# A change to a kernel

A Trainium2 kernel in raw Bass. Each change is traced through the code before it is run; then its result is given, and at the end why.

## The inputs

The reference program's inputs, by name, type and shape:

~~~text
L0_attn_x: float32 [8, 256, 128]
L0_attn_wq: float32 [1024, 128]
L0_attn_w_kv_down: float32 [64, 128]
L0_attn_w_k_up: float32 [1024, 64]
L0_attn_w_v_up: float32 [1024, 64]
L0_attn_wo: float32 [128, 1024]
L0_ffn_gate_w: float32 [128, 8]
L0_ffn_gate_b: float32 [8]
L0_ffn_w1: float32 [8, 128, 512]
L0_ffn_b1: float32 [8, 512]
L0_ffn_w2: float32 [8, 512, 128]
L0_ffn_b2: float32 [8, 128]
~~~

## The kernel

This version passes the check below. Parts that the changes do not touch are left out, as marked.

~~~python
from contextlib import ExitStack
import numpy as np
import concourse.bass as bass
from concourse import mybir
F32 = mybir.dt.float32
F32R = mybir.dt.float32r
BF16 = mybir.dt.bfloat16
I32 = mybir.dt.int32
U32 = mybir.dt.uint32
ALU = mybir.AluOpType
ACT = mybir.ActivationFunctionType
X_AXIS = mybir.AxisListType.X
P = 128
B, S, C = 8, 256, 128
NT = B * S // P
TPB = S // P
H, HD = 16, 64
HALF = HD // 2
LAT = 64
NG = 4
HPG = H // NG
NP = H // 2
NI = 2 * NG
E, FF = 8, 512
FB = FF // P
TOP_K = 2
NR = NT + E - 2
B1W = E * FF // P
BW = B1W + E * C // P
LN_EPS = 1e-5
NEG = -1e30
SW = P + S
def host_constants():
    f = np.float32
    inv = (f(1.0) / f(10000.0) ** (np.arange(0, HD, 2, dtype=f) / f(HD))).astype(f)
    ang = np.arange(S, dtype=f)[None, :] * np.tile(inv, HPG)[:, None]
# ... lines 37 to 49 left out
def wait(eng, s, v):
    if not isinstance(v, int) or v > 0:
        eng.wait_ge(s, v)
def build(nc, x, wqT, w_down, w_downT, w_kupT, w_vup, woT, gate_w, gate_b, w1, b1, w2, b2,
          c_rot, c_ident, c_mask, c_before, c_expert, c_excl, c_incl, c_tile, out):
    with ExitStack() as ctx:
        def sb(name, shape, dt=F32):
            return ctx.enter_context(nc.sbuf_tensor(name, shape, dt))
        def sem(name):
            return ctx.enter_context(nc.semaphore(name))
        bank = [ctx.enter_context(nc.psum_tensor(f"bank{i}", [P, 512], F32)) for i in range(8)]
        s_bank, t_bank, j_bank, o_bank, y_bank = bank[0:2], bank[2:4], bank[4:6], bank[6], bank[7]
        sorted_x = nc.dram_tensor("sorted_x", [NR * P, C], F32).ap()
        sorted_g = nc.dram_tensor("sorted_g", [NR * P, C], F32).ap()
        ident = sb("ident", [P, P])
        mask = sb("mask", [P, SW])
        x_sb = sb("x_sb", [P, NT, C])
        xn = sb("xn", [P, NT, C])
        gate = xn
        xnT_h = sb("xnT_h", [P, NT * P], F32R)
        xnT_l = sb("xnT_l", [P, NT * P], F32R)
        rot = sb("rot", [P, 2, 2 * S])
# ... lines 72 to 76 left out
        lat_all = sb("lat_all", [P, 2, NT, LAT], F32R)
# ... lines 78 to 83 left out
        b2_sb = sb("b2_sb", [3, E * C], BF16)
        rot_out = sb("rot_out", [P, 2, 2, 2 * S])
        staged = sb("staged", [P, 2, 2, 2, S])
        qk_sb = sb("qk_sb", [P, 2, NP, S])
        masked = sb("masked", [P, 2, SW])
        negmax = sb("negmax", [P, 2, 2])
        rowsum = sb("rowsum", [P, 2, 2])
        rden = sb("rden", [P, 2, 2])
        pexp = sb("pexp", [P, 2, SW])
        probs = sb("probs", [P, 2, SW])
        probsT = sb("probsT", [P, 2, 2, SW], F32R)
        lat = sb("lat", [P, 2, 2, 3 * LAT], F32R)
        ctxT = sb("ctxT", [P, NP, S])
        y_keep = sb("y_keep", [P, 4, C])
        gated = sb("gated", [P, 2, C])
        res = sb("res", [P, 2, C])
        def start_tensors():
            with ExitStack() as ph:
                t = {}
                for name, shape, dt in (
                        ("wq_in", [P, H * HD], F32), ("wdn", [LAT, C], F32), ("wdnT", [C, LAT], F32),
                        ("wdnT_h", [C, LAT], F32R), ("wdnT_l", [C, LAT], F32R),
                        ("wkup", [LAT, H * HD], F32), ("wv_sb", [P, NP, LAT], F32), ("wo_sb", [P, NP, C], F32),
                        ("gw", [C, E], F32), ("gw_h", [C, E], F32R), ("gw_l", [C, E], F32R), ("gb", [P, E], F32),
                        ("cex", [P, NT, E], F32), ("cexcl", [P, E, E], F32), ("cincl", [P, E, E], F32),
                        ("ctile", [1, NR, E], F32), ("cbef", [P, P], F32), ("cbef16", [P, P], BF16),
                        ("halfneg", [P, NT], F32), ("zeros", [P, C], F32),
                        ("st6", [P, NT, 6], F32), ("mv", [P, NT, 2], F32), ("veps", [P, NT], F32),
                        ("rstd", [P, NT], F32), ("lg", [P, NT, E], F32), ("top", [P, NT, E], F32),
                        ("topi", [P, NT, E], U32), ("topf", [P, NT, 2], F32), ("estar", [P, NT], F32),
                        ("hot", [P, NT, E], F32), ("hot16", [P, NT, E], BF16), ("cnt_i", [P, E], I32),
                        ("tiles_i", [P, E], I32), ("tiles_f", [P, E], F32), ("prod", [P, 2, E, E], F32),
                        ("excl", [P, E], F32), ("incl", [P, E], F32), ("base", [P, E], F32),
                        ("rank", [P, NT, E], F32), ("rank2", [P, NT, E], F32), ("posf", [P, NT], F32),
                        ("cmp", [1, NR, E], F32), ("tef", [1, NR], F32),
                        ("bias_in", [P, BW], F32), ("bias_rest", [P, 2, BW], F32), ("bias_parts", [P, 3, BW], BF16)):
                    t[name] = ph.enter_context(nc.sbuf_tensor(name, shape, dt))
                return t
        T = start_tensors()
# ... lines 123 to 163 left out
        proj_done = sem("proj_done")
        rope_done = sem("rope_done")
        staged_ready = sem("staged_ready")
# ... lines 167 to 170 left out
        rden_ready = sem("rden_ready")
        probs_ready = sem("probs_ready")
# ... lines 173 to 175 left out
        pv_done = sem("pv_done")
        ctx_ready = sem("ctx_ready")
        lat_ready = sem("lat_ready")
        y_done = sem("y_done")
        y_read = sem("y_read")
        res_ready = sem("res_ready")
        out_done = sem("out_done")
# ... lines 183 to 191 left out
        e_done = sem("e_done")
        z_ready = sem("z_ready")
        g_ready = sem("g_ready")
        g_out = sem("g_out")
        g_in = sem("g_in")
        NC_IN = 7
        rows = (slice(0, P), slice(P, SW))
        def program(eng, start, body, experts):
            start()
            body(0, False)
            experts()
            body(1, False)
            with eng.Fori(2, B - 1) as b:
                body(b, False)
            body(B - 1, True)
        def over_tile_pairs(eng, pair):
            pair(0)
            with eng.Fori(1, NR // 2) as m:
                pair(2 * m)
        def early(b):
            return isinstance(b, int) and b < 2
        block = ctx.enter_context(nc.Block())
        @block.sync
        def _(sp):
            def place(b, g):
                sp.wait_ge(staged_ready, NI * b + 2 * g + 2)
                sp.sem_inc(store_turn, 1)
                wait(sp, scores_done, H * b + HPG * (g + 1) - H)
                for hh in range(HPG):
                    for half in range(2):
                        to = HD * (hh % 2) + HALF * half
                        sp.dma_start(qk_sb[to:to + HALF, :, 2 * g + hh // 2, :],
                                     staged[HALF * hh:HALF * (hh + 1), g % 2, half]).then_inc(qk_in[g], 16)
            def start():
                sp.sem_inc(out_done, 16)
                xv = x.rearrange("b (n p) c -> p (b n) c", p=P)
                def rows_in(q):
                    n = slice(q * NT // 4, (q + 1) * NT // 4)
                    sp.dma_start(x_sb[:, n, :], xv[:, n, :]).then_inc(x_in[q], 16)
                rows_in(0)
                sp.dma_start(T["wdn"][:], w_down).then_inc(wk_in, 16)
                sp.dma_start(T["wkup"][:], w_kupT).then_inc(wk_in, 16)
                sp.dma_start(T["wq_in"][:], wqT).then_inc(wq_in, 16)
                sp.dma_start(ident[:], c_ident).then_inc(id_in, 16)
                sp.dma_start(rot[:], c_rot).then_inc(m_in, 16)
                for q in range(1, 4):
                    rows_in(q)
# ... lines 239 to 257 left out
                for i in range(3):
                    sp.dma_start(b1_sb[i:i + 1, :].rearrange("a (p f) -> a p f", f=B1W),
                                 T["bias_parts"][:, i, 0:B1W]).then_inc(fb_spread, 16)
                    sp.dma_start(b2_sb[i:i + 1, :].rearrange("a (p f) -> a p f", p=P),
                                 T["bias_parts"][:, i, B1W:BW]).then_inc(fb_spread, 16)
            def store(b):
                ov = out.rearrange("b (n p) c -> b p n c", p=P)[bass.ds(b, 1)].rearrange("a p n c -> (a p) n c")
                sp.dma_start(ov, res[:]).then_inc(out_done, 16)
            def body(b, last):
                if not last:
                    for g in range(NG):
                        place(b + 1, g)
                if not early(b):
                    sp.wait_ge(res_ready, b - 1)
                    sp.sem_inc(store_turn, 1)
                    store(b)
                if last:
                    for k in range(2):
                        sp.wait_ge(res_ready, B - 1 + k)
                        store(k)
            def experts():
                sp.wait_ge(scattered, 16 * NT)
                def pair(j):
                    for i in range(2):
                        wait(sp, xsT_done, j + i - 1)
                        sp.dma_start(xs[:, i, :], sorted_x[bass.ds((j + i) * P, P), :]).then_inc(xs_in[i], 16)
                over_tile_pairs(sp, pair)
                for q in range(2):
                    n = slice(q * NR // 2, (q + 1) * NR // 2)
                    sp.wait_ge(g_ready, q + 1)
                    sp.dma_start(sorted_g.rearrange("(j p) c -> p j c", p=P)[:, n, :], z[:, n, :]).then_inc(g_out, 16)
            program(sp, start, body, experts)
            sp.wait_ge(out_done, 16 * B + 16)
        @block.gpsimd
        def _(pool):
            def rotated(b, n):
                pool.wait_ge(rope_done, NI * b + n + 1)
                g = n // 2
                if g >= 2:
                    pool.wait_ge(qk_in[g - 2], 128 * b + 128)
                else:
                    wait(pool, qk_in[g + 2], 128 * b)
                pool.tensor_tensor(staged[:, g % 2, :, n % 2, :], rot_out[:, n % 2, :, 0:S], rot_out[:, n % 2, :, S:2 * S],
                                   op=ALU.add).then_inc(staged_ready, 1)
            def scale(b, h):
                pool.wait_ge(rden_ready, H * b + h + 1)
                wait(pool, probsT_done, H * b + h - 1)
                pool.sem_inc(scale_turn, 1)
                for i, c in enumerate(rows):
                    m = pool.tensor_scalar(probs[:, h % 2, c], pexp[:, h % 2, c], rden[:, h % 2, i:i + 1], 1.0,
                                           ALU.mult, ALU.mult)
                m.then_inc(probs_ready, 1)
            def scatter(n):
                if n == 0:
                    pool.wait_ge(zero_out, 16)
                    pool.wait_ge(pos_ready, 1)
                pool.indirect_dma_start(
                    out=sorted_x, out_offset=bass.IndirectOffsetOnAxis(ap=pos[:, n:n + 1], axis=0),
                    in_=xn[:, n, :], in_offset=None).then_inc(scattered, 16)
            def gather(n):
                if n == 0:
                    pool.wait_ge(scattered, 16 * NT)
                    pool.wait_ge(g_out, 32)
                pool.indirect_dma_start(
                    out=gate[:, n, :], out_offset=None, in_=sorted_g,
                    in_offset=bass.IndirectOffsetOnAxis(ap=pos[:, n:n + 1], axis=0)).then_inc(g_in, 16)
            def start():
                pool.memset(T["zeros"][:], 0.0).then_inc(zero_ready, 1)
                pool.memset(mask[:, P:2 * P], 0.0)
                pool.memset(lat[:].bitcast(F32), 0.0)
                pool.memset(T["halfneg"][:], -0.5).then_inc(zero_ready, 1)
                pool.wait_ge(zero_ready, 2)
                for q in range(4):
                    n = slice(q * NT // 4, (q + 1) * NT // 4)
                    pool.wait_ge(var_ready, q + 1)
                    pool.tensor_tensor(T["rstd"][:, n], T["veps"][:, n], T["halfneg"][:, n],
                                       op=ALU.pow).then_inc(rstd_ready, 1)
                    if q < 2:
                        for n in (2 * q, 2 * q + 1):
                            rotated(0, n)
                for n in range(4, NI):
                    rotated(0, n)
            def body(b, last):
                for h in range(H):
                    if not early(b):
                        if h + 1 < H:
                            scale(b, h + 1)
                        elif not last:
                            scale(b + 1, 0)
                    elif h == H - 1 and b == 1:
                        scale(2, 0)
                    if h % 2 == 0 and h > 0 and not last:
                        rotated(b + 1, h // 2 - 1)
                    if early(b) and h >= 4:
                        for n in ((2 * h - 8, 2 * h - 7) if h < 8 else (h,)):
                            (scatter, gather)[b](n)
                if not last:
                    rotated(b + 1, NI - 1)
            program(pool, start, body, lambda: None)
        @block.vector
        def _(dve):
            step = [0]
            def then(ins):
                step[0] += 1
                ins.then_inc(dve_step, 1)
                dve.wait_ge(dve_step, step[0])
            def rotate(b, n):
                dve.wait_ge(proj_done, NI * b + n + 1)
                wait(dve, staged_ready, NI * b + n - 1)
                for r in range(2):
                    m = dve.tensor_tensor(rot_out[:, n % 2, r, :], j_bank[n % 2][:], rot[:, r, :], op=ALU.mult)
                m.then_inc(rope_done, 1)
            def row_max(b, h):
                for i, c in enumerate(rows):
                    t = dve.tensor_tensor_reduce(masked[:, h % 2, c], s_bank[h % 2][:, c], mask[:, c], -1.0, -NEG * 1e8,
                                                 ALU.add, ALU.min, negmax[:, h % 2, i:i + 1])
                t.then_inc(masked_ready, 1)
            def denominators(b, h, ahead=True):
                dve.wait_ge(exp_done, H * b + h + 1)
                if ahead:
                    dve.wait_ge(scores_done, H * b + h + 3)
                dve.reciprocal(rden[:, h % 2, :], rowsum[:, h % 2, :]).then_inc(rden_ready, 1)
            def scale(b, h):
                dve.wait_ge(rden_ready, H * b + h + 1)
                wait(dve, probsT_done, H * b + h - 1)
                for i, c in enumerate(rows):
                    m = dve.tensor_scalar(probs[:, h % 2, c], pexp[:, h % 2, c], rden[:, h % 2, i:i + 1], None, ALU.mult)
                m.then_inc(probs_ready, 1)
            def probs_low(b, h):
                dve.wait_ge(probsT_high, H * b + h + 1)
                dve.tensor_tensor(probsT[:, h % 2, 1, :], t_bank[h % 2][:, 0:SW], probsT[:, h % 2, 0, :].bitcast(F32),
                                  op=ALU.subtract).then_inc(probsT_ready, 1)
            def stats(q):
                dve.wait_ge(x_in[q], 16)
                n4 = range(q * NT // 4, (q + 1) * NT // 4)
                for n in n4:
                    last = dve.bn_stats(T["st6"][:, n, :], x_sb[:, n, :])
                then(last)
                for n in n4:
                    last = dve.bn_aggr(T["mv"][:, n, :], T["st6"][:, n, :])
                then(last)
                n = slice(q * NT // 4, (q + 1) * NT // 4)
                dve.tensor_scalar(T["veps"][:, n], T["mv"][:, n, 1], LN_EPS, None, ALU.add).then_inc(var_ready, 1)
            def normalise(q):
                dve.wait_ge(rstd_ready, q + 1)
                for n in range(q * NT // 4, (q + 1) * NT // 4):
                    dve.tensor_scalar(xn[:, n, :], x_sb[:, n, :], T["mv"][:, n, 0:1], T["rstd"][:, n:n + 1],
                                      ALU.subtract, ALU.mult).then_inc(xn_ready, 1)
            def turned_low(q):
                dve.wait_ge(xT_high, q + 1)
                c = slice(q * 512, (q + 1) * 512)
                dve.tensor_tensor(xnT_l[:, c], bank[q][:], xnT_h[:, c].bitcast(F32), op=ALU.subtract).then_inc(xT_low, 1)
# ... lines 410 to 427 left out
            def route_place():
# ... lines 429 to 446 left out
                then(dve.tensor_reduce(T["tef"][:], T["cmp"][:], X_AXIS, ALU.add))
                dve.tensor_scalar(tile_e[:], T["tef"][:], float(E - 1), None, ALU.min).then_inc(tile_ready, 1)
            def split_biases():
                parts, rest = T["bias_parts"], T["bias_rest"]
# ... lines 451 to 456 left out
            def start():
                def weight_low(n, lo, hi, whole, k):
                    dve.wait_ge(wsplit_high, n + 1)
                    dve.scalar_tensor_tensor(out=lo, in0=whole, scalar=k, in1=hi.bitcast(F32), op0=ALU.mult,
                                             op1=ALU.subtract).then_inc(wsplit_low, 1)
                dve.memset(ones16[:], 1.0).then_inc(hot_ready, 1)
                stats(0)
                normalise(0)
                weight_low(0, wq_l[:], wq_h[:], T["wq_in"][:], HD ** -0.5)
                for q in range(2):
                    dve.wait_ge(wk_high, q + 1)
                    c = slice(q * 512, (q + 1) * 512)
                    dve.tensor_tensor(wk_l[:, c], bank[4 + q][:], wk_h[:, c].bitcast(F32),
                                      op=ALU.subtract).then_inc(wk_low, 1)
                turned_low(0)
                dve.wait_ge(m_in, 48)
                for n in range(2):
                    rotate(0, n)
                for q in range(1, 4):
                    stats(q)
                    normalise(q)
                    for n in (2 * q, 2 * q + 1):
                        rotate(0, n)
                    turned_low(q)
                weight_low(1, T["wdnT_l"][:], T["wdnT_h"][:], T["wdnT"][:], 1.0)
                weight_low(2, T["gw_l"][:], T["gw_h"][:], T["gw"][:], 1.0)
                for q in range(2):
                    dve.wait_ge(lat_high, q + 1)
                    n = slice(q * NT // 2, (q + 1) * NT // 2)
                    dve.tensor_tensor(lat_all[:, 1, n, :], bank[2 + q][:].rearrange("p (n l) -> p n l", l=LAT),
                                      lat_all[:, 0, n, :].bitcast(F32), op=ALU.subtract).then_inc(lat_low, 1)
                dve.wait_ge(zero_ready, 2)
                for h in range(3):
                    dve.wait_ge(scores_done, h + 1)
                    if h == 2:
                        dve.wait_ge(exp_done, 1)
                    row_max(0, h)
                dve.wait_ge(c_in, 16 * NC_IN)
                dve.tensor_copy(T["cbef16"][:], T["cbef"][:]).then_inc(hot_ready, 1)
                denominators(0, 0, ahead=False)
                scale(0, 0)
            def body(b, last):
                for h in range(H):
                    if h + 1 < H:
                        denominators(b, h + 1, ahead=(h + 3 < H or not last))
                    elif not last:
                        denominators(b + 1, 0)
                    if h + 3 < H:
                        row_max(b, h + 3)
                    elif not last:
                        row_max(b + 1, h + 3 - H)
                    if early(b) and (h + 1 < H or b == 0):
                        scale(b + (h + 1) // H, (h + 1) % H)
                    if h == 0:
                        wait(dve, pv_done, H * b)
                        dve.tensor_copy(lat[:, :, :, LAT:2 * LAT],
                                        lat_all[:, :, bass.ds(2 * b, 2), :].bitcast(F32)).then_inc(lat_ready, 1)
                    probs_low(b, h)
                    if h % 2 == 0 and h > 0 and not last:
                        rotate(b + 1, h // 2 - 1)
                    if isinstance(b, int) and b == 0 and h < 4:
                        (route_top, route_index, split_biases, route_place)[h]()
                if not last:
                    rotate(b + 1, NI - 1)
                dve.wait_ge(y_done, b + 1)
                if early(b):
                    dve.tensor_copy(y_keep[:, 2 * b:2 * b + 2, :].rearrange("p n c -> p (n c)"),
                                    y_bank[:, 0:2 * C]).then_inc(y_read, 1)
                else:
                    dve.wait_ge(g_in, 16 * NT)
                    dve.wait_ge(out_done, 16 * b - 16)
                    dve.tensor_tensor(gated[:].rearrange("p n c -> p (n c)"), y_bank[:, 0:2 * C],
                                      gate[:, bass.ds(2 * b, 2), :].rearrange("p n c -> p (n c)"),
                                      op=ALU.mult).then_inc(y_read, 1)
                    dve.wait_ge(y_read, b + 1)
                    dve.tensor_tensor(res[:], gated[:], x_sb[:, bass.ds(2 * b, 2), :], op=ALU.add).then_inc(res_ready, 1)
                if last:
                    for k in range(2):
                        dve.tensor_tensor(y_keep[:, 2 * k:2 * k + 2, :], y_keep[:, 2 * k:2 * k + 2, :],
                                          gate[:, 2 * k:2 * k + 2, :], op=ALU.mult).then_inc(y_read, 1)
                        dve.wait_ge(y_read, B + k + 1)
                        dve.wait_ge(out_done, 16 * (B - 1 + k))
                        dve.tensor_tensor(res[:], y_keep[:, 2 * k:2 * k + 2, :], x_sb[:, 2 * k:2 * k + 2, :],
                                          op=ALU.add).then_inc(res_ready, 1)
            def experts():
                def pair(j):
                    dve.wait_ge(xsT_done, j + 2)
                    wait(dve, h_done, j)
                    dve.tensor_copy(xsT[:].rearrange("p i n -> p (i n)"), bank[0][:, 0:2 * P]).then_inc(xsT_ready, 2)
                    for i in range(2):
                        dve.wait_ge(hidT_done, j + i + 1)
                        wait(dve, e_done, j + i - 1)
                        dve.tensor_copy(hidT[:, i].rearrange("p k n -> p (k n)"), t_bank[i][:]).then_inc(hidT_ready, 1)
                    for i in range(2):
                        dve.wait_ge(e_done, j + i + 1)
                        dve.tensor_scalar(z[:, bass.ds(j + i, 1), :].rearrange("p a c -> p (a c)"), bank[6 + i][:, 0:C],
                                          float(TOP_K), None, ALU.mult).then_inc(z_ready, 1)
                over_tile_pairs(dve, pair)
            program(dve, start, body, experts)
        @block.scalar
        def _(act):
            def exponentials(b, h):
                act.wait_ge(masked_ready, H * b + h + 1)
                wait(act, probs_ready, H * b + h - 1)
                for i, c in enumerate(rows):
                    e = act.activation(pexp[:, h % 2, c], masked[:, h % 2, c], ACT.Exp, bias=negmax[:, h % 2, i:i + 1],
                                       scale=-1.0, accum_out=rowsum[:, h % 2, i:i + 1])
                e.then_inc(exp_done, 1)
            def probs_high(b, h):
                act.wait_ge(probsT_done, H * b + h + 1)
                wait(act, pv_done, H * b + h - 1)
                act.copy(probsT[:, h % 2, 0, :], t_bank[h % 2][:, 0:SW]).then_inc(probsT_high, 1)
            def ctx_out(b, p):
                act.wait_ge(pv_done, H * b + 2 * p + 2)
                if p == 0:
                    wait(act, y_done, b)
                act.copy(ctxT[:, p, :], o_bank[:, 0:S]).then_inc(ctx_ready, 1)
            def start():
                act.wait_ge(wq_in, 16)
                act.mul(wq_h[:], T["wq_in"][:], HD ** -0.5).then_inc(wsplit_high, 1)
                act.wait_ge(wk_done, 1)
                for q in range(2):
                    act.copy(wk_h[:, q * 512:(q + 1) * 512], bank[4 + q][:]).then_inc(wk_high, 1)
                for q in range(4):
                    act.wait_ge(xT_done, q + 1)
                    act.copy(xnT_h[:, q * 512:(q + 1) * 512], bank[q][:]).then_inc(xT_high, 1)
                act.wait_ge(w_in, 48)
                act.copy(T["wdnT_h"][:], T["wdnT"][:]).then_inc(wsplit_high, 1)
                act.wait_ge(c_in, 16 * NC_IN)
                act.copy(T["gw_h"][:], T["gw"][:]).then_inc(wsplit_high, 1)
                act.wait_ge(vo_done, 1)
                for q in range(2):
                    act.copy(vo_sb[:, 4 * q:4 * q + 4, :].rearrange("p n c -> p (n c)"), bank[6 + q][:]).then_inc(vo_ready, 1)
                for q in range(2):
                    act.wait_ge(lat_done, q + 1)
                    n = slice(q * NT // 2, (q + 1) * NT // 2)
                    act.copy(lat_all[:, 0, n, :], bank[2 + q][:].rearrange("p (n l) -> p n l", l=LAT)).then_inc(lat_high, 1)
                for h in range(2):
                    exponentials(0, h)
            def body(b, last):
                for h in range(H):
                    if h + 2 < H:
                        exponentials(b, h + 2)
                    elif not last:
                        exponentials(b + 1, h + 2 - H)
                    probs_high(b, h)
                    if h % 2 == 0 and h > 0:
                        ctx_out(b, h // 2 - 1)
                ctx_out(b, NP - 1)
            def experts():
                def pair(j):
                    for i in range(2):
                        act.wait_ge(h_done, j + i + 1)
                        wait(act, hidT_done, j + i - 1)
                        act.activation(hid[:, i, :], j_bank[i][:], ACT.Gelu).then_inc(hid_ready, 1)
                over_tile_pairs(act, pair)
                for q in range(2):
                    n = slice(q * NR // 2, (q + 1) * NR // 2)
                    act.wait_ge(z_ready, (q + 1) * NR // 2)
                    act.activation(z[:, n, :], z[:, n, :], ACT.Silu).then_inc(g_ready, 1)
            program(act, start, body, experts)
        @block.tensor
        def _(pe):
            def split_matmul(o, lhs, rhs, start=True, stop=True):
                (lh, ll), (rh, rl) = lhs, rhs
                pe.matmul(o, lh, rh, start=start, stop=False)
                pe.matmul(o, lh, rl, start=False, stop=False)
                return pe.matmul(o, ll, rh, start=False, stop=stop)
            def project(b, n):
                g, w = n // 2, ((wq_h, wq_l), (wk_h, wk_l))[n % 2]
                wait(pe, rope_done, NI * b + n - 1)
                for half in range(2):
                    c = slice((2 * g + half) * P, (2 * g + half + 1) * P)
                    m = split_matmul(j_bank[n % 2][:, half * S:(half + 1) * S], [v[:, c] for v in w],
                                     [v[:, bass.ds(b * S, S)] for v in (xnT_h, xnT_l)])
                m.then_inc(proj_done, 1)
            def scores(b, h):
                r, p = slice(HD * (h % 2), HD * (h % 2) + HD), h // 2
                if h % HPG == 0:
                    pe.wait_ge(qk_in[h // HPG], 128 * b + 128)
                wait(pe, masked_ready, H * b + h - 1)
                pe.matmul(s_bank[h % 2][:, 0:P], qk_sb[r, 0, p, 0:P], qk_sb[r, 1, p, 0:P], start=True, stop=True)
                pe.matmul(s_bank[h % 2][:, P:SW], qk_sb[r, 0, p, P:S], qk_sb[r, 1, p, :],
                          start=True, stop=True).then_inc(scores_done, 1)
            def turn(b, h):
                pe.wait_ge(probs_ready, H * b + h + 1)
                wait(pe, probsT_ready, H * b + h - 1)
                for k in range(3):
                    t = pe.transpose(t_bank[h % 2][:, k * P:(k + 1) * P], probs[:, h % 2, k * P:(k + 1) * P], ident[:])
                t.then_inc(probsT_done, 1)
            def values(b, h):
                if h == 0:
                    pe.wait_ge(lat_ready, b + 1)
                if h % 2 == 0:
                    wait(pe, ctx_ready, NP * b + h // 2)
                pe.wait_ge(probsT_ready, H * b + h + 1)
                c = slice(LAT, 3 * LAT) if h % 2 == 0 else slice(0, 2 * LAT)
                split_matmul(o_bank[:, 0:S], [lat[:, k, 0, c] for k in range(2)],
                             [probsT[:, h % 2, k, 0:S] for k in range(2)], start=(h % 2 == 0), stop=False)
                split_matmul(o_bank[:, P:S], [lat[:, k, 1, c] for k in range(2)],
                             [probsT[:, h % 2, k, S:SW] for k in range(2)], start=False,
                             stop=(h % 2 == 1)).then_inc(pv_done, 1)
            def output(b, p):
                if p == 0:
                    wait(pe, y_read, b)
                pe.wait_ge(ctx_ready, NP * b + p + 1)
                for i in range(2):
                    m = pe.matmul(y_bank[:, i * C:(i + 1) * C], ctxT[:, p, i * P:(i + 1) * P], vo_sb[:, p, :],
                                  start=(p == 0 and i == 0), stop=(p == NP - 1), skip_group_check=True)
                if p == NP - 1:
                    m.then_inc(y_done, 1)
# ... lines 668 to 672 left out
            def count_tokens():
                hot16 = T["hot16"]
                pe.wait_ge(hot_ready, 3)
                pe.matmul(y_bank[:, 0:NT * E], T["cbef16"][:], hot16[:].rearrange("p n e -> p (n e)"),
                          start=True, stop=False, skip_group_check=True)
                for n in range(NT - 1):
                    pe.matmul(y_bank[:, (n + 1) * E:NT * E].rearrange("p (n e) -> p n e", e=E), ones16[:],
                              hot16[:, n:n + 1, :].broadcast_to([P, NT - 1 - n, E]),
                              start=False, stop=(n == NT - 2), skip_group_check=True)
                for n in range(NT):
                    m = pe.matmul(y_bank[:, 256:256 + E], ones16[:], hot16[:, n, :], start=False, stop=(n == NT - 1),
                                  skip_group_check=True)
                m.then_inc(cnt_done, 1)
# ... lines 686 to 721 left out
            def body(b, last):
                for h in range(H):
                    if h + 3 < H:
                        scores(b, h + 3)
                    elif not last:
                        scores(b + 1, h + 3 - H)
                    if isinstance(b, int) and b == 0 and h == 0:
                        pe.wait_ge(lat_low, 2)
                    turn(b, h)
                    if h > 0:
                        values(b, h - 1)
                    first = isinstance(b, int) and b == 0
                    if first and h == 2:
                        count_tokens()
                    if first and h == 7:
                        pe.wait_ge(pos_ready, 1)
                        for p in range(3):
                            output(b, p)
                    elif h % 2 and h >= (9 if first else 3):
                        output(b, h // 2 - 1)
                    if h % 2 and not last and h < H - 1:
                        project(b + 1, h // 2)
                values(b, H - 1)
                if not last:
                    project(b + 1, NI - 1)
                output(b, NP - 1)
            def experts():
                pe.wait_ge(fb_spread, 96)
                pe.wait_ge(f_in, 16 * (1 + FB))
                pe.wait_ge(tile_ready, 1)
                pe.wait_ge(masked_ready, H + 3)
                pe.wait_ge(rope_done, 2 * NI)
                pe.wait_ge(y_read, 1)
                def pair(j):
                    e = [pe.value_load(tile_e[0:1, bass.ds(j + i, 1)], min_val=0, max_val=E - 1) for i in range(2)]
                    for i in range(2):
                        wait(pe, xs_in[i], j * 8 + 16)
                        wait(pe, xsT_ready, j)
                        pe.transpose(bank[0][:, i * P:(i + 1) * P], xs[:, i, :], ident[:]).then_inc(xsT_done, 1)
                    for i in range(2):
                        pe.wait_ge(xsT_ready, j + 2)
                        wait(pe, hid_ready, j + i - 1)
                        pe.matmul(j_bank[i][:], ones16[0:3, :], b1_sb[:, bass.ds(e[i] * FF, FF)], start=True, stop=False)
                        pe.matmul(j_bank[i][:], xsT[:, i, :], w1_sb[:, bass.ds(e[i] * FF, FF)],
                                  start=False, stop=True).then_inc(h_done, 1)
                    for i in range(2):
                        pe.wait_ge(hid_ready, j + i + 1)
                        wait(pe, hidT_ready, j + i - 1)
                        for k in range(FB):
                            t = pe.transpose(t_bank[i][:, k * P:(k + 1) * P], hid[:, i, k * P:(k + 1) * P], ident[:])
                        t.then_inc(hidT_done, 1)
                    for i in range(2):
                        pe.wait_ge(hidT_ready, j + i + 1)
                        wait(pe, z_ready, j + i - 1)
                        pe.matmul(bank[6 + i][:, 0:C], ones16[0:3, :], b2_sb[:, bass.ds(e[i] * C, C)], start=True, stop=False)
                        for k in range(FB):
                            m = pe.matmul(bank[6 + i][:, 0:C], hidT[:, i, k, :],
                                          w2_sb[:, k, :, :].rearrange("p e c -> p (e c)")[:, bass.ds(e[i] * C, C)],
                                          start=False, stop=(k == FB - 1))
                        m.then_inc(e_done, 1)
                over_tile_pairs(pe, pair)
                pe.wait_ge(z_ready, NR)
            program(pe, start, body, experts)
def kernel(**inputs):
    import concourse.bacc as bacc
    from concourse.bass_utils import run_bass_kernel_spmd
    g = {k: np.asarray(v) for k, v in inputs.items()}
    by_half = lambda w: w.reshape(NG, HPG, 2, HALF, -1).transpose(4, 0, 2, 1, 3).reshape(w.shape[1], H * HD)
    arrays = {
        "x": g["L0_attn_x"],
        "wqT": by_half(g["L0_attn_wq"]),
        "w_down": g["L0_attn_w_kv_down"],
        "w_downT": g["L0_attn_w_kv_down"].T,
        "w_kupT": by_half(g["L0_attn_w_k_up"]),
        "w_vup": g["L0_attn_w_v_up"].reshape(NP, 2 * HD, LAT).transpose(1, 0, 2),
        "woT": g["L0_attn_wo"].reshape(C, NP, 2 * HD).transpose(2, 1, 0),
        "gate_w": g["L0_ffn_gate_w"],
        "gate_b": g["L0_ffn_gate_b"],
        "w1": g["L0_ffn_w1"],
        "b1": g["L0_ffn_b1"],
        "w2": g["L0_ffn_w2"],
        "b2": g["L0_ffn_b2"],
        **host_constants(),
    }
    arrays = {k: np.ascontiguousarray(v) for k, v in arrays.items()}
    nc = bacc.Bacc("TRN2", target_bir_lowering=False, num_devices=1)
    aps = {k: nc.dram_tensor(f"in_{k}", v.shape, mybir.dt.from_np(v.dtype), kind="ExternalInput").ap()
           for k, v in arrays.items()}
    out = nc.dram_tensor("out", (B, S, C), F32, kind="ExternalOutput").ap()
    build(nc, **aps, out=out)
    r = run_bass_kernel_spmd(nc, [{f"in_{k}": v for k, v in arrays.items()}], core_ids=[0])
    return r.results[0]["out"]
~~~

## The check

Each version is built for the chip and then run in the instruction-level simulator with its race detector on. The run must end, and the outputs must be finite and agree with the reference within bounds. A version can fail by a data race, a semaphore race, a deadlock, NaN or inf, wrong values, a read of memory that it has not written, or a refusal by the build. The simulator fills memory that was never written with NaN and refuses most reads of bytes that still belong to an earlier tile.

## Change 1, to the kernel above

~~~diff
--- before.py
+++ after.py
@@ -87,14 +87,14 @@
         qk_sb = sb("qk_sb", [P, 2, NP, S])
         masked = sb("masked", [P, 2, SW])
         negmax = sb("negmax", [P, 2, 2])
-        rowsum = sb("rowsum", [P, 2, 2])
-        rden = sb("rden", [P, 2, 2])
-        pexp = sb("pexp", [P, 2, SW])
+        rowsum = sb("rowsum", [P, 4, 2])
+        rden = sb("rden", [P, 4, 2])
+        pexp = sb("pexp", [P, 4, SW])
         probs = sb("probs", [P, 2, SW])
         probsT = sb("probsT", [P, 2, 2, SW], F32R)
         lat = sb("lat", [P, 2, 2, 3 * LAT], F32R)
         ctxT = sb("ctxT", [P, NP, S])
-        y_keep = sb("y_keep", [P, 4, C])
+        y_keep = sb("y_keep", [P, 2, C])
         gated = sb("gated", [P, 2, C])
         res = sb("res", [P, 2, C])
         def start_tensors():
@@ -195,21 +195,28 @@
         g_out = sem("g_out")
         g_in = sem("g_in")
         NC_IN = 7
+        POOL_HEADS = 5
         rows = (slice(0, P), slice(P, SW))
-        def program(eng, start, body, experts):
+        def program(eng, start, body, finish, experts):
             start()
             body(0, False)
+            finish(0)
             experts()
             body(1, False)
             with eng.Fori(2, B - 1) as b:
                 body(b, False)
             body(B - 1, True)
+            finish(B - 1)
         def over_tile_pairs(eng, pair):
             pair(0)
             with eng.Fori(1, NR // 2) as m:
                 pair(2 * m)
-        def early(b):
-            return isinstance(b, int) and b < 2
+        def at(b, *which):
+            return isinstance(b, int) and b in which
+        def after(b, h):
+            return (b, h + 1) if h + 1 < H else (b + 1, 0)
+        def by_pool(b, h):
+            return not at(b, 0, 1) or (b == 0 and h < POOL_HEADS)
         block = ctx.enter_context(nc.Block())
         @block.sync
         def _(sp):
@@ -264,17 +271,22 @@
                 ov = out.rearrange("b (n p) c -> b p n c", p=P)[bass.ds(b, 1)].rearrange("a p n c -> (a p) n c")
                 sp.dma_start(ov, res[:]).then_inc(out_done, 16)
             def body(b, last):
-                if not last:
-                    for g in range(NG):
-                        place(b + 1, g)
-                if not early(b):
+                if not at(b, 0):
+                    place(b, NG - 1)
+                if not at(b, 0, 1):
                     sp.wait_ge(res_ready, b - 1)
                     sp.sem_inc(store_turn, 1)
+                    store(b - 1)
+                if not last:
+                    for g in range(NG - 1):
+                        place(b + 1, g)
+                else:
+                    sp.wait_ge(res_ready, B - 1)
+                    store(0)
+            def finish(b):
+                if b == B - 1:
+                    sp.wait_ge(res_ready, B)
                     store(b)
-                if last:
-                    for k in range(2):
-                        sp.wait_ge(res_ready, B - 1 + k)
-                        store(k)
             def experts():
                 sp.wait_ge(scattered, 16 * NT)
                 def pair(j):
@@ -286,7 +298,7 @@
                     n = slice(q * NR // 2, (q + 1) * NR // 2)
                     sp.wait_ge(g_ready, q + 1)
                     sp.dma_start(sorted_g.rearrange("(j p) c -> p j c", p=P)[:, n, :], z[:, n, :]).then_inc(g_out, 16)
-            program(sp, start, body, experts)
+            program(sp, start, body, finish, experts)
             sp.wait_ge(out_done, 16 * B + 16)
         @block.gpsimd
         def _(pool):
@@ -304,7 +316,7 @@
                 wait(pool, probsT_done, H * b + h - 1)
                 pool.sem_inc(scale_turn, 1)
                 for i, c in enumerate(rows):
-                    m = pool.tensor_scalar(probs[:, h % 2, c], pexp[:, h % 2, c], rden[:, h % 2, i:i + 1], 1.0,
+                    m = pool.tensor_scalar(probs[:, h % 2, c], pexp[:, h % 4, c], rden[:, h % 4, i:i + 1], 1.0,
                                            ALU.mult, ALU.mult)
                 m.then_inc(probs_ready, 1)
             def scatter(n):
@@ -337,23 +349,19 @@
                             rotated(0, n)
                 for n in range(4, NI):
                     rotated(0, n)
+                scale(0, 0)
             def body(b, last):
                 for h in range(H):
-                    if not early(b):
-                        if h + 1 < H:
-                            scale(b, h + 1)
-                        elif not last:
-                            scale(b + 1, 0)
-                    elif h == H - 1 and b == 1:
-                        scale(2, 0)
-                    if h % 2 == 0 and h > 0 and not last:
-                        rotated(b + 1, h // 2 - 1)
-                    if early(b) and h >= 4:
+                    if not (last and h == H - 1) and by_pool(*after(b, h)):
+                        scale(*after(b, h))
+                    if h == 1 and not at(b, 0):
+                        rotated(b, NI - 1)
+                    if h % 2 and h > 1 and not last:
+                        rotated(b + 1, (h - 3) // 2)
+                    if at(b, 0, 1) and h >= 4:
                         for n in ((2 * h - 8, 2 * h - 7) if h < 8 else (h,)):
                             (scatter, gather)[b](n)
-                if not last:
-                    rotated(b + 1, NI - 1)
-            program(pool, start, body, lambda: None)
+            program(pool, start, body, lambda b: None, lambda: None)
         @block.vector
         def _(dve):
             step = [0]
@@ -361,12 +369,13 @@
                 step[0] += 1
                 ins.then_inc(dve_step, 1)
                 dve.wait_ge(dve_step, step[0])
-            def rotate(b, n):
-                dve.wait_ge(proj_done, NI * b + n + 1)
-                wait(dve, staged_ready, NI * b + n - 1)
-                for r in range(2):
-                    m = dve.tensor_tensor(rot_out[:, n % 2, r, :], j_bank[n % 2][:], rot[:, r, :], op=ALU.mult)
-                m.then_inc(rope_done, 1)
+            def rotate(b, n, r):
+                if r == 0:
+                    dve.wait_ge(proj_done, NI * b + n + 1)
+                    wait(dve, staged_ready, NI * b + n - 1)
+                m = dve.tensor_tensor(rot_out[:, n % 2, r, :], j_bank[n % 2][:], rot[:, r, :], op=ALU.mult)
+                if r == 1:
+                    m.then_inc(rope_done, 1)
             def row_max(b, h):
                 for i, c in enumerate(rows):
                     t = dve.tensor_tensor_reduce(masked[:, h % 2, c], s_bank[h % 2][:, c], mask[:, c], -1.0, -NEG * 1e8,
@@ -376,12 +385,14 @@
                 dve.wait_ge(exp_done, H * b + h + 1)
                 if ahead:
                     dve.wait_ge(scores_done, H * b + h + 3)
-                dve.reciprocal(rden[:, h % 2, :], rowsum[:, h % 2, :]).then_inc(rden_ready, 1)
+                dve.reciprocal(rden[:, h % 4, :], rowsum[:, h % 4, :]).then_inc(rden_ready, 1)
             def scale(b, h):
+                if at(b, 0) and h == POOL_HEADS:
+                    dve.wait_ge(probs_ready, h)
                 dve.wait_ge(rden_ready, H * b + h + 1)
                 wait(dve, probsT_done, H * b + h - 1)
                 for i, c in enumerate(rows):
-                    m = dve.tensor_scalar(probs[:, h % 2, c], pexp[:, h % 2, c], rden[:, h % 2, i:i + 1], None, ALU.mult)
+                    m = dve.tensor_scalar(probs[:, h % 2, c], pexp[:, h % 4, c], rden[:, h % 4, i:i + 1], None, ALU.mult)
                 m.then_inc(probs_ready, 1)
             def probs_low(b, h):
                 dve.wait_ge(probsT_high, H * b + h + 1)
@@ -471,12 +482,14 @@
                 turned_low(0)
                 dve.wait_ge(m_in, 48)
                 for n in range(2):
-                    rotate(0, n)
+                    for r in range(2):
+                        rotate(0, n, r)
                 for q in range(1, 4):
                     stats(q)
                     normalise(q)
                     for n in (2 * q, 2 * q + 1):
-                        rotate(0, n)
+                        for r in range(2):
+                            rotate(0, n, r)
                     turned_low(q)
                 weight_low(1, T["wdnT_l"][:], T["wdnT_h"][:], T["wdnT"][:], 1.0)
                 weight_low(2, T["gw_l"][:], T["gw_h"][:], T["gw"][:], 1.0)
@@ -494,50 +507,58 @@
                 dve.wait_ge(c_in, 16 * NC_IN)
                 dve.tensor_copy(T["cbef16"][:], T["cbef"][:]).then_inc(hot_ready, 1)
                 denominators(0, 0, ahead=False)
-                scale(0, 0)
+            def latents(b):
+                wait(dve, pv_done, H * b)
+                dve.tensor_copy(lat[:, :, :, LAT:2 * LAT],
+                                lat_all[:, :, bass.ds(2 * b, 2), :].bitcast(F32)).then_inc(lat_ready, 1)
+            def gate_product(b):
+                dve.wait_ge(y_done, b + 1)
+                dve.wait_ge(g_in, 16 * NT)
+                dve.wait_ge(out_done, 16 * b)
+                dve.tensor_tensor(gated[:].rearrange("p n c -> p (n c)"), y_bank[:, 0:2 * C],
+                                  gate[:, bass.ds(2 * b, 2), :].rearrange("p n c -> p (n c)"),
+                                  op=ALU.mult).then_inc(y_read, 1)
+            def residual(b):
+                dve.wait_ge(y_read, b + 1)
+                dve.tensor_tensor(res[:], gated[:], x_sb[:, bass.ds(2 * b, 2), :], op=ALU.add).then_inc(res_ready, 1)
             def body(b, last):
                 for h in range(H):
-                    if h + 1 < H:
-                        denominators(b, h + 1, ahead=(h + 3 < H or not last))
-                    elif not last:
-                        denominators(b + 1, 0)
+                    if not (last and h == H - 1):
+                        denominators(*after(b, h), ahead=(h + 3 < H or not last))
                     if h + 3 < H:
                         row_max(b, h + 3)
                     elif not last:
                         row_max(b + 1, h + 3 - H)
-                    if early(b) and (h + 1 < H or b == 0):
-                        scale(b + (h + 1) // H, (h + 1) % H)
+                    if not last and not by_pool(*after(b, h)):
+                        scale(*after(b, h))
+                    probs_low(b, h)
                     if h == 0:
-                        wait(dve, pv_done, H * b)
-                        dve.tensor_copy(lat[:, :, :, LAT:2 * LAT],
-                                        lat_all[:, :, bass.ds(2 * b, 2), :].bitcast(F32)).then_inc(lat_ready, 1)
-                    probs_low(b, h)
-                    if h % 2 == 0 and h > 0 and not last:
-                        rotate(b + 1, h // 2 - 1)
-                    if isinstance(b, int) and b == 0 and h < 4:
+                        latents(b)
+                        if not at(b, 0, 1):
+                            rotate(b, NI - 1, 1)
+                    elif not last:
+                        if h % 2:
+                            rotate(b + 1, h // 2, 0)
+                        else:
+                            rotate(b + 1, h // 2 - 1, 1)
+                    if h == 2 and not at(b, 0, 1):
+                        gate_product(b - 1)
+                    if h == 3 and not at(b, 0, 1):
+                        residual(b - 1)
+                    if at(b, 0) and h < 4:
                         (route_top, route_index, split_biases, route_place)[h]()
-                if not last:
-                    rotate(b + 1, NI - 1)
-                dve.wait_ge(y_done, b + 1)
-                if early(b):
-                    dve.tensor_copy(y_keep[:, 2 * b:2 * b + 2, :].rearrange("p n c -> p (n c)"),
-                                    y_bank[:, 0:2 * C]).then_inc(y_read, 1)
+                    if last and h == 8:
+                        dve.wait_ge(out_done, 16 * (B - 1))
+                        then(dve.tensor_tensor(y_keep[:], y_keep[:], gate[:, 0:2, :], op=ALU.mult))
+                        dve.tensor_tensor(res[:], y_keep[:], x_sb[:, 0:2, :], op=ALU.add).then_inc(res_ready, 1)
+            def finish(b):
+                if b == 0:
+                    rotate(1, NI - 1, 1)
+                    dve.wait_ge(y_done, 1)
+                    dve.tensor_copy(y_keep[:].rearrange("p n c -> p (n c)"), y_bank[:, 0:2 * C]).then_inc(y_read, 1)
                 else:
-                    dve.wait_ge(g_in, 16 * NT)
-                    dve.wait_ge(out_done, 16 * b - 16)
-                    dve.tensor_tensor(gated[:].rearrange("p n c -> p (n c)"), y_bank[:, 0:2 * C],
-                                      gate[:, bass.ds(2 * b, 2), :].rearrange("p n c -> p (n c)"),
-                                      op=ALU.mult).then_inc(y_read, 1)
-                    dve.wait_ge(y_read, b + 1)
-                    dve.tensor_tensor(res[:], gated[:], x_sb[:, bass.ds(2 * b, 2), :], op=ALU.add).then_inc(res_ready, 1)
-                if last:
-                    for k in range(2):
-                        dve.tensor_tensor(y_keep[:, 2 * k:2 * k + 2, :], y_keep[:, 2 * k:2 * k + 2, :],
-                                          gate[:, 2 * k:2 * k + 2, :], op=ALU.mult).then_inc(y_read, 1)
-                        dve.wait_ge(y_read, B + k + 1)
-                        dve.wait_ge(out_done, 16 * (B - 1 + k))
-                        dve.tensor_tensor(res[:], y_keep[:, 2 * k:2 * k + 2, :], x_sb[:, 2 * k:2 * k + 2, :],
-                                          op=ALU.add).then_inc(res_ready, 1)
+                    gate_product(b)
+                    residual(b)
             def experts():
                 def pair(j):
                     dve.wait_ge(xsT_done, j + 2)
@@ -552,15 +573,15 @@
                         dve.tensor_scalar(z[:, bass.ds(j + i, 1), :].rearrange("p a c -> p (a c)"), bank[6 + i][:, 0:C],
                                           float(TOP_K), None, ALU.mult).then_inc(z_ready, 1)
                 over_tile_pairs(dve, pair)
-            program(dve, start, body, experts)
+            program(dve, start, body, finish, experts)
         @block.scalar
         def _(act):
             def exponentials(b, h):
                 act.wait_ge(masked_ready, H * b + h + 1)
-                wait(act, probs_ready, H * b + h - 1)
+                wait(act, probs_ready, H * b + h - 3)
                 for i, c in enumerate(rows):
-                    e = act.activation(pexp[:, h % 2, c], masked[:, h % 2, c], ACT.Exp, bias=negmax[:, h % 2, i:i + 1],
-                                       scale=-1.0, accum_out=rowsum[:, h % 2, i:i + 1])
+                    e = act.activation(pexp[:, h % 4, c], masked[:, h % 2, c], ACT.Exp, bias=negmax[:, h % 2, i:i + 1],
+                                       scale=-1.0, accum_out=rowsum[:, h % 4, i:i + 1])
                 e.then_inc(exp_done, 1)
             def probs_high(b, h):
                 act.wait_ge(probsT_done, H * b + h + 1)
@@ -600,8 +621,11 @@
                     elif not last:
                         exponentials(b + 1, h + 2 - H)
                     probs_high(b, h)
+                    if h == 0 and not at(b, 0, 1):
+                        ctx_out(b - 1, NP - 1)
                     if h % 2 == 0 and h > 0:
                         ctx_out(b, h // 2 - 1)
+            def finish(b):
                 ctx_out(b, NP - 1)
             def experts():
                 def pair(j):
@@ -614,7 +638,7 @@
                     n = slice(q * NR // 2, (q + 1) * NR // 2)
                     act.wait_ge(z_ready, (q + 1) * NR // 2)
                     act.activation(z[:, n, :], z[:, n, :], ACT.Silu).then_inc(g_ready, 1)
-            program(act, start, body, experts)
+            program(act, start, body, finish, experts)
         @block.tensor
         def _(pe):
             def split_matmul(o, lhs, rhs, start=True, stop=True):
@@ -725,25 +749,27 @@
                         scores(b, h + 3)
                     elif not last:
                         scores(b + 1, h + 3 - H)
-                    if isinstance(b, int) and b == 0 and h == 0:
+                    if at(b, 0) and h == 0:
                         pe.wait_ge(lat_low, 2)
                     turn(b, h)
                     if h > 0:
                         values(b, h - 1)
-                    first = isinstance(b, int) and b == 0
-                    if first and h == 2:
+                    elif not at(b, 0, 1):
+                        values(b - 1, H - 1)
+                    if at(b, 0) and h == 2:
                         count_tokens()
-                    if first and h == 7:
+                    if at(b, 0) and h == 7:
                         pe.wait_ge(pos_ready, 1)
                         for p in range(3):
                             output(b, p)
-                    elif h % 2 and h >= (9 if first else 3):
+                    elif h == 1 and not at(b, 0, 1):
+                        output(b - 1, NP - 1)
+                    elif h % 2 and h >= (9 if at(b, 0) else 3):
                         output(b, h // 2 - 1)
-                    if h % 2 and not last and h < H - 1:
+                    if h % 2 == 0 and not last:
                         project(b + 1, h // 2)
+            def finish(b):
                 values(b, H - 1)
-                if not last:
-                    project(b + 1, NI - 1)
                 output(b, NP - 1)
             def experts():
                 pe.wait_ge(fb_spread, 96)
@@ -781,7 +807,7 @@
                         m.then_inc(e_done, 1)
                 over_tile_pairs(pe, pair)
                 pe.wait_ge(z_ready, NR)
-            program(pe, start, body, experts)
+            program(pe, start, body, finish, experts)
 def kernel(**inputs):
     import concourse.bacc as bacc
     from concourse.bass_utils import run_bass_kernel_spmd
~~~

### Trace

1. Diff in order:
   - `rowsum`, `rden`, `pexp` go to 4 slots; `y_keep` shrinks to 2 rows.
   - `program` gains `finish`; `at`, `after`, `by_pool` replace `early`.
   - SP: `place(b, 3)` moves one body later. Stores become `store(b - 1)`, then `store(0)` in the last body and `store(7)` in `finish`.
   - Pool takes `scale` for heads 0..4 of batch 0; `rotated` shifts.
   - DVE: `rotate` is split in halves. `gate_product`/`residual` of batch b-1 move into body b at h 2 and 3. The kept batch 0 is finished at h 8 of the last body.
   - ACT: the `probs_ready` wait is loosened by two; `ctx_out(b-1, 7)` is deferred.
   - PE: `values(b-1, 15)` and `output(b-1, 7)` are deferred; `project` moves to even h.

2. Space. `pexp` adds 2·384·4 = 3072 bytes, `rowsum` and `rden` add 16 each, and `y_keep` drops 1024. Growth is 2080 bytes per partition; the total cannot be formed because allocations are left out.

3. Four slots. `exponentials(b, h)` overwrites `pexp[h % 4]`, last read by the scale of head h-4. That scale brings `probs_ready` to 16b+h-3, exactly the new wait. H = 16 is a multiple of 4, so slots line up across batches. `denominators` writes `rden[h % 4]` after `exp_done` 16b+h+1, and ACT had passed the same `probs_ready` count by then. `masked` and `negmax` stay at two slots: `row_max(b, h+3)` follows the wait `exp_done` ≥ 16b+h+2, which covers their reader, head h+1. All of these are ordered.

4. Do two engines mix increments on `probs_ready`? Pool gives counts 1..5 (heads 0..4 of batch 0). DVE's first is head 5, behind `dve.wait_ge(probs_ready, h)` with h = 5. DVE continues through (1,15), count 32. Pool's (2,0) waits `rden_ready` ≥ 33, incremented by `denominators(2, 0)`, which DVE issues after `scale(1, 15)`; the DVE queue is strict FIFO in the Trainium skill's tensor engine page. `probsT_done` ≥ 31 protects `probs[0]`. The operands are SBUF ones already used in this Pool form, so they are legal.

5. Rotations. PE projects n = 0..7 at h = 0,2..14. DVE runs half 0 of n at h = 2n+1 and half 1 at h = 2n+2. For n = 7, half 1 falls in `finish(0)` for batch 1, and at h = 0 of body b for b = 2..7. Each pair happens once. `project(b+1, 1)` at h = 2 needs `rope_done` 8b+8, supplied by `rotate(b, 7, 1)` at h = 0. Batch 1's `rope_done` reaches 16 in DVE's `finish(0)`, before its experts, so PE's wait for 16 there is met.

6. Can Pool and SP block each other? In body 1 Pool's `rotated(1, 7)` waits `qk_in[1]` ≥ 256, from SP's `place(1, 1)` in body 0. Then `staged_ready` 16 releases `place(1, 3)`, needed by Pool's `rotated(2, 2)` at h = 7 and by `scores(1, 12)` at h = 9. In body 2, `rotated(2, 7)` releases `place(2, 3)`. SP then waits `res_ready` 1, from DVE h = 3, and goes on to `place(3, 0)`, which Pool needs only for `rotated(3, 4)` at h = 11. No cycle appears.

7. Deferred attention tail, body 2. PE at h = 0 does `turn(2, 0)` then `values(1, 15)`, giving `pv_done` 32. DVE does `probs_low(2, 0)`, then `latents(2)` waiting 32. ACT's `ctx_out(1, 7)` gives `ctx_ready` 16, which both `values(2, 0)` and `output(1, 7)` need at h = 1. `y_done` 2 releases `gate_product(1)` at DVE h = 2; its `y_read` 2 releases `output(2, 0)` at PE h = 3. `ctx_out(2, 0)` waits `y_done` 2 before replacing `ctxT[0]`. Each wait has an earlier supplier.

8. Now `res`, a single buffer. `out_done` starts at 16. Stores run in the order 1, 2, 3, 4, 5, 6, 0, 7. After `store(k)` for k ≤ 6 the count is 16(k+1); after `store(6)` it is 112, after `store(0)` 128, after `store(7)` 144. The final SP wait is 16·8+16 = 144, which agrees.

9. Who guards each overwrite of `res`? `residual(k)` relies on `dve.wait_ge(out_done, 16 * b)` in `gate_product(k)`. For k = 1 it is 16, the initial count. For k = 2 it is 32, so `store(1)` has landed. For k = 6, at h = 2 of body 7, it is 96, so `store(5)` has landed. At h = 8 of body 7 the batch 0 result waits for 16·7 = 112, so `store(6)` has landed. These are exact. The product into `y_keep` is separated from its reader by `then`.

10. Does k = 7 in `finish(B - 1)` fit too? Its wait is 16·7 = 112, the count already met at h = 8. But `store(0)` was issued from `res` in between, on `res_ready` 7, and completes only at 128. `residual(7)` then executes `dve.tensor_tensor(res[:], gated[:], ...)` over the same bytes.

11. Could another chain order them? After h = 8 DVE waits on `exp_done`, `scores_done`, `probsT_high`, `y_done` 8, `g_in` and `y_read`. These come from ACT, PE, finished gathers and DVE itself. SP issues no `place` after `store(0)`: `place(7, 3)` came before it. So neither the issue nor the completion of that DMA is behind any of these waits. The old code waited `16 * (B - 1 + k)`, 128 for its second kept store; that wait went with the removed block. The seven remaining heads give the DMA time, but no ordering; only the full completion count proves the transfer is done, as the Trainium skill's DMA page says.

12. Remaining places. `gated` is reused only after `residual(k-1)`, by `out_done` through SP. The last body's `gate[:, 0:2, :]` read is behind `g_in` 16·NT, waited on since body 2. The left-out parts of `start`, the `route_*` functions, `split_biases`, `turn_rows` and `host_constants` are not judged.

13. Weighing. The one fault found is the unordered pair on `res`: the `store(0)` DMA read against DVE's `residual(7)` write, behind a wait 16 too low. It lacks an edge on every schedule, and the race detector is on. Values would probably come out right from timing alone, so a data race is the expected first failure.

Verdict before the run: it fails with a data race (chance of passing: 4 in 100).

### Result

The version failed with a data race.

~~~text
RaceCondition: Single-core race (core 0)
WRITE(res) without proper synchronization with prior op READ(res) that updates out_done to 128, but this WRITE only waited on out_done >= 112. The prior op is SDMA packets on HWDGE queue of SP (qSPDynamicHW) engines 0,1,2,3,4,5,6,7,8,9,10,11,12,13,14,15 (#321 on engine 0).
Prior Instruction I-342 :  SP DMACopy wait:S[res_ready]>=7 out=[dt.float32@out_set:[[128, 128], [16384, 2], [1, 128]]] in=[dt.float32@res_set:[[256, 128], [128, 2], [1, 128]]] queue=qSPDynamicHW mode=Copy oob_is_err=True cce_op=AluOpType.bypass single_packet=False ant_dge_precooked=True  update:S[out_done]+=16
Current Instruction I-1850 : DVE TensorTensor wait:S[y_read]>=8 out=[dt.float32@res_set:[[256, 128], [1, 256]]] in=[dt.float32@gated_set:[[256, 128], [1, 256]], dt.float32@x_sb_set+1792:[[2048, 128], [1, 256]]] op=AluOpType.add  update:S[res_ready]++1
~~~

## Trying a fix

Step 10 found it: the READ(res) is `store(0)`, waiting `res_ready` 7 and raising `out_done` to 128. The WRITE is `residual(7)`, behind only 112 from `gate_product(7)`. The last product must wait for 128, while products 1 to 6 keep their exact counts.

~~~diff
--- before.py
+++ after.py
@@ -515,5 +515,5 @@
                 dve.wait_ge(y_done, b + 1)
                 dve.wait_ge(g_in, 16 * NT)
-                dve.wait_ge(out_done, 16 * b)
+                dve.wait_ge(out_done, 16 * (B if at(b, B - 1) else b))
                 dve.tensor_tensor(gated[:].rearrange("p n c -> p (n c)"), y_bank[:, 0:2 * C],
                                   gate[:, bass.ds(2 * b, 2), :].rearrange("p n c -> p (n c)"),
~~~

For b = 7 the wait becomes 128, reached only when `store(0)` has completed, so both `gated` and `res` are free. SP issues that store on `res_ready` 7, given at h 8, so no cycle forms. Calls for 1 to 6, the loop's included, keep 16b, and the final 144 still fits. No bytes are added. The remaining risk is a fault in the last store or in the values, which the stop at `residual(7)` hid. Chance of passing: 91 in 100.

The patched version passed the check.

The run confirms that waiting for 128 removes the race on `res` and that the run ends with agreeing values; the patched version was not run on a chip. It is a cure. It gives up a possible overlap: the product into `gated` for batch 7 now also waits for `store(0)`, though only `residual(7)` writes `res`. A wait between `gate_product(b)` and `residual(b)` in `finish` is another place for it.

## Why change 1 failed

The rule is in the Trainium skill's DMA page: only the full completion count shows that a DMA is done. Before the change, each kept batch had its own wait, `dve.wait_ge(out_done, 16 * (B - 1 + k))`, ahead of its write of `res`.

A chip is exposed too, because nothing holds the write back if the store is late. Batch 0's output rows could then receive batch 7's values. Seven heads of work lie between, so a hit is likely rare (not run).

The trace in hindsight. The verdict before the run was right. Steps 10 and 11 decided it and hold: the first found the count one store short, the second that no other chain orders the pair. The recount of steps 2 and 8 agrees: the growth is 3072 + 32 - 1024 = 2080 bytes, and the final `out_done` is 16·8 + 16 = 144.

The patched version settles the doubts over `probs_ready`, the rotations and the deferred tail for the checker only. Step 12 left the omitted functions unjudged, and nothing rested on them.

To carry over. When stores from a single buffer are reordered and one is inserted out of sequence, recount the completion semaphore store by store. A wait of 16 times the batch index that is exact before the inserted store falls one store short after it.
